# A change to a kernel

A Trainium2 kernel in Tile. Each change is traced through the code before it is run; then its result is given, and at the end why.

## The inputs

From the reference program:

~~~python
kernel_name = 'mk_cond_resid_d1_seqx_r4_8c6c49'
_drawn_inputs = setup_inputs
def setup_inputs(seed: int=0):
    np.random.seed(seed)
    _w = jnp.asarray
    def _rec_inputs():
        import jax
        import jax.numpy as jnp
        _rk = jax.random.key(seed)
        x = -0.0002928 + 1 * jax.random.normal(jax.random.fold_in(_rk, 1), (64, 64, 256), jnp.float32)
        _lenS = 64 - jax.random.randint(jax.random.fold_in(_rk, 7), (64,), 0, max(1, 64 // 4) + 1, jnp.int32)
        _lenS2 = 64 - jax.random.randint(jax.random.fold_in(_rk, 8), (64,), 0, max(1, 64 // 4) + 1, jnp.int32)
        cond_256 = -0.106481 + 1.03144 * jax.random.normal(jax.random.fold_in(_rk, 11), (64, 64), jnp.float32)
        return (x, cond_256)
    x, cond_256 = _rec_inputs()
    def _L0_cond_setup():
        import jax, jax.numpy as jnp
        import numpy as np
        TOP_K = 2
        EPS = 1e-06
        B, S, H, G, E, M = (2, 512, 256, 64, 8, 512)
        key = jax.random.key(seed)
        ks = jax.random.split(key, 16)
        s_h = 1.0 / np.sqrt(H)
        s_g = 1.0 / np.sqrt(G)
        s_m = 1.0 / np.sqrt(M)
        return {'x': jax.random.normal(ks[0], (B, S, H), jnp.float32), 'genre_embed': jax.random.normal(ks[1], (B, 1, G), jnp.float32), 'rms_w': jnp.ones((H,), jnp.float32), 'wg_W': jax.random.normal(ks[2], (H, E), jnp.float32) * s_h, 'wg_b': jnp.zeros((E,), jnp.float32), 'gg_W': jax.random.normal(ks[3], (G, E), jnp.float32) * s_g, 'gg_b': jnp.zeros((E,), jnp.float32), 'W1': jax.random.normal(ks[4], (E, H, M), jnp.float32) * s_h, 'b1': jnp.zeros((E, M), jnp.float32), 'W2': jax.random.normal(ks[5], (E, M, M), jnp.float32) * s_m, 'b2': jnp.zeros((E, M), jnp.float32), 'W3': jax.random.normal(ks[6], (E, M, H), jnp.float32) * s_m, 'b3': jnp.zeros((E, H), jnp.float32)}
    _L0_cond_all = _L0_cond_setup()
    _L0_cond_in = {k: v for k, v in _L0_cond_all.items() if k in ('rms_w', 'wg_W', 'wg_b', 'gg_W', 'gg_b', 'W1', 'b1', 'W2', 'b2', 'W3', 'b3')}
    del _L0_cond_all
    return {'x': x, 'cond_256': cond_256, 'L0_cond_rms_w': _L0_cond_in['rms_w'], 'L0_cond_wg_W': _L0_cond_in['wg_W'], 'L0_cond_wg_b': _L0_cond_in['wg_b'], 'L0_cond_gg_W': _L0_cond_in['gg_W'], 'L0_cond_gg_b': _L0_cond_in['gg_b'], 'L0_cond_W1': _L0_cond_in['W1'], 'L0_cond_b1': _L0_cond_in['b1'], 'L0_cond_W2': _L0_cond_in['W2'], 'L0_cond_b2': _L0_cond_in['b2'], 'L0_cond_W3': _L0_cond_in['W3'], 'L0_cond_b3': _L0_cond_in['b3']}
def setup_inputs(seed=0):
    import zlib
    import numpy as np
    out = dict(_drawn_inputs(seed))
    spreads = {'L0_cond_rms_w': (1.0, 0.2),
     'L0_cond_wg_b': (0.0, 0.1),
     'L0_cond_gg_b': (0.0, 0.1),
     'L0_cond_b1': (0.0, 0.32),
     'L0_cond_b2': (0.0, 0.1),
     'L0_cond_b3': (0.0, 0.1)}
    factors = {}
    for name, (base, spread) in spreads.items():
        noise = np.random.default_rng([zlib.crc32(name.encode()), seed]).standard_normal(out[name].shape)
        drawn = base * np.exp(spread * noise) if base else spread * noise
        out[name] = jnp.asarray(drawn.astype(out[name].dtype))
    for name, factor in factors.items():
        out[name] = (out[name] * factor).astype(out[name].dtype)
    return out
~~~

## The kernel

This version passes the check below. Parts that the changes do not touch are left out, as marked.

~~~python
from contextlib import ExitStack
import numpy as np
import concourse.bass as bass
import concourse.tile as tile
from concourse import mybir
from concourse.bass import ts
from concourse.masks import make_identity
from concourse._compat import with_exitstack
F32 = mybir.dt.float32
F16 = mybir.dt.float16
I32 = mybir.dt.int32
AF = mybir.ActivationFunctionType
ALU = mybir.AluOpType
AX = mybir.AxisListType
EPS = 1e-6
BIG = 3.0e38
SHAPES = [
    (5, 6, (16, 15, 14, 12, 11, 11, 10, 9)),
    (7, 2, (16, 16, 15, 12, 12, 12, 11, 10)),
    (6, 3, (16, 16, 16, 15, 14, 12, 12, 11)),
    (6, 4, (16, 16, 15, 12, 12, 12, 11, 10)),
    (7, 1, (16, 16, 16, 16, 14, 12, 12, 11)),
# ... lines 23 to 62 left out
):
    nc = tc.nc
    V = nc.vector
    P = 128
    B, S, H = x.shape
    G = cond.shape[1]
    E, _, M = W1.shape
    NT = B * S
    NI = NT // P
    TPB = 4
    NG = NI // TPB
    HC = H // P
    MC = M // P
    REP = P // B
    TOPK = 2
    NA = 8
    GA = NA // TPB
    NB = NI - NA
    BT = 128
    SQ = 32
    NPAIR = NT * TOPK
    NREST = (NPAIR - TOPK * BT + E * (BT - 1)) // BT
    NSURE = (NPAIR - E * BT) // BT
    NQ = (NSURE - 3 * E) // 4
    NP = (NSURE - E - 4 * NQ) // 2
    KN = 3
    NQT = min(q for q, _, _ in SHAPES)
    NS = len(SHAPES)
    RING = 3
    SLOTS = 4
    M2, HB = M // 2, MC // 2
    GC = 16
    NCH = TOPK * NI // GC
    xrows = x.rearrange("b s h -> (b s) h")
    orows = out.rearrange("b s h -> (b s) h")
    xr = xrows.rearrange("(p i) h -> p i h", p=P)
    our = orows.rearrange("(p i) h -> p i h", p=P)
    cwdA = tc.dram_tile([NT, E], F32, name="cwdA")
    cwdR = tc.dram_tile([NT, E], F32, name="cwdR")
    const = ctx.enter_context(tc.tile_pool(name="const", bufs=1))
    wall = ctx.enter_context(tc.tile_pool(name="wall", bufs=1))
    psum = ctx.enter_context(tc.tile_pool(name="psum", bufs=1, space=bass.MemoryType.PSUM))
    PB = [psum.tile([P, 512], F32, tag=f"pb{k}", name=f"pb{k}") for k in range(8)]
    def buf(pool, shape, name, dt=F32):
        return pool.tile(shape, dt, tag=name, name=name)
    rings = {}
    def ring(pool, shape, tag, bufs, b, dt=F32):
        if tag not in rings:
            rings[tag] = [buf(pool, shape, f"{tag}_{k}", dt) for k in range(bufs)]
        return rings[tag][b % bufs]
    rwT = const.tile([P, HC], F32, name="rwT")
    wg_in = const.tile([P, HC, E], F32, name="wg_in")
    cond_sb = const.tile([B, G], F32, name="cond_sb")
    gg_sb = const.tile([G + 2, E], F32, name="gg_sb")
    vecs = const.tile([2 * E * MC, P], F32, name="vecs")
    b3_sb = const.tile([P, E, H], F32, name="b3_sb")
    w1r = [wall.tile([P, HC, M], F32, name=f"w1r{k}") for k in range(RING)]
    w2a = wall.tile([P, E, MC, M], F32, name="w2a")
    w3r = [wall.tile([P, MC, H], F32, name=f"w3r{k}") for k in range(RING)]
    big = wall.tile([P, NG - GA, TPB, H], F32, name="big")
    bigf = big.rearrange("p j k h -> p (j k h)")
    hid = [wall.tile([P, MC, SLOTS * BT], F32, name=f"hid{k}") for k in range(2)]
    ident = const.tile([P, P], F32, name="ident")
    make_identity(nc, ident)
    nc.gpsimd.dma_start(cond_sb, cond)
    nc.gpsimd.dma_start(gg_sb[G : G + 1, :], gg_b.unsqueeze(0))
    nc.gpsimd.dma_start(gg_sb[G + 1 : G + 2, :], wg_b.unsqueeze(0))
    ones = const.tile([P, P], F32, name="ones")
    V.memset(ones, 1.0)
    ones16 = const.tile([P, P], F16, name="ones16")
    V.memset(ones16, 1.0)
    tri = const.tile([P, P], F16, name="tri")
    nc.gpsimd.affine_select(
        out=tri, in_=ones16, pattern=[[1, P]], compare_op=ALU.is_gt, fill=0.0, base=0, channel_multiplier=-1
    )
    ntri = const.tile([P, P], F16, name="ntri")
    V.memset(ntri, -1.0)
    nc.gpsimd.affine_select(
        out=ntri, in_=ntri, pattern=[[1, P]], compare_op=ALU.is_ge, fill=0.0, base=0, channel_multiplier=-1
    )
    fresh = const.tile([P, NB, E], F32, name="fresh")
    V.memset(fresh, 0.0)
    V.memset(fresh[:, :, 0:1], -BIG)
    iotx = const.tile([P, P, GC], F16, name="iotx")
    nc.gpsimd.iota(iotx, [[1, P], [0, GC]], base=0, channel_multiplier=0, allow_small_or_imprecise_dtypes=True)
    iot = const.tile([P, 1], F32, name="iot")
    nc.gpsimd.iota(iot, [[0, 1]], base=0, channel_multiplier=1, allow_small_or_imprecise_dtypes=True)
    KE = KN * E
    eidx = const.tile([P, E], F32, name="eidx")
    nc.gpsimd.iota(eidx, [[1, E]], base=0, channel_multiplier=0, allow_small_or_imprecise_dtypes=True)
    shp = const.tile([P, NS, E + 2], F32, name="shp")
    known = [
# ... lines 155 to 157 left out
    each = np.ascontiguousarray(np.broadcast_to(np.array(known, np.float32), (P, NS, E + 2)))
    nc.gpsimd.dma_start(shp, nc.inline_tensor(each, name="shapes").ap())
    whole = const.tile([P, GC, NREST], F16, name="whole")
    OFFA = NT // 2 - 4
    assert OFFA % NI >= NA
    toka = const.tile([P, NA], F32, name="toka")
    nc.gpsimd.iota(toka, [[1, NA]], base=-OFFA, channel_multiplier=NI, allow_small_or_imprecise_dtypes=True)
    both = const.tile([P, P // 2], F32, name="both")
    nc.gpsimd.tensor_tensor(both, ident[:, 0 : P // 2], ident[:, P // 2 : P], ALU.add)
    quad = const.tile([P, SQ], F32, name="quad")
    nc.gpsimd.tensor_tensor(quad, both[:, 0:SQ], both[:, SQ : 2 * SQ], ALU.add)
    idxA = const.tile([P, E], I32, name="idxA")
    idxR = const.tile([P, NREST], I32, name="idxR")
    ebt = const.tile([P, 1], I32, name="ebt")
    nex = const.tile([P, 1], I32, name="nex")
    vT = const.tile([P, 2, E, MC], F32, name="vT")
    xin = [big[:, j % (NG - GA)] for j in range(NG)]
    def load_x(j, n=1):
        k = j % (NG - GA)
        nc.sync.dma_start(
            big[:, k : k + n], xr[:, j * TPB : (j + n) * TPB, :].rearrange("p (j k) h -> p j k h", j=n)
        )
    gx = ctx.enter_context(tc.tile_pool(name="gx", bufs=1))
    def t2(name, n, dt=F32):
        return buf(gx, [P, n], name, dt)
    def t3(name, n):
        return buf(gx, [P, n, E], name)
    def te(name, dt=F32):
        return buf(gx, [P, E], name, dt)
# ... lines 187 to 196 left out
    TB = [PB[k] for k in (0, 1, 2, 5, 4)]
    def squares(i, eng):
        xi = xin[i // TPB][:, i % TPB, :]
        if eng == "A":
            nc.scalar.activation(sqs[eng], xi, AF.Square, accum_out=ss[:, i : i + 1])
        else:
            V.tensor_tensor_reduce(sqs[eng], xi, xi, 1.0, 0.0, ALU.mult, ALU.add, ss[:, i : i + 1])
    def turn(j, c, n, eng, bank):
        turn_pe(j, c, bank)
        turn_copy(n, eng, bank)
    def turn_pe(j, c, bank, ks=range(TPB)):
        for k in ks:
            nc.tensor.transpose(TB[bank][:, ts(k, P)], xin[j][:, k, ts(c, P)], ident)
    def turned(n):
        return hid[1 - n // 4][:, n % 4] if n < 8 else (qs[0] + mixA[2:])[n - 8]
    def turn_copy(n, eng, bank):
        tp, xTc = TB[bank], turned(n)
        if eng == "V":
            V.tensor_copy(xTc, tp)
        else:
            nc.scalar.copy(xTc, tp)
    def gates(c, bufs):
        for q, n in enumerate(bufs):
            nc.tensor.matmul(
                PB[3][32 * q : 32 * q + 32, :],
                lhsT=wg_sb[:, c, :],
                rhs=turned(n),
                start=c == 0,
                stop=c == HC - 1,
            )
    HT = TPB * P // 2
    def gates_2(bufs, bank, order):
        for q, c in order:
            for h in range(2):
                r = 32 * (2 * q + h)
                nc.tensor.matmul(
                    bank[r : r + 32, 0:HT],
                    lhsT=wg_sb[:, c, :],
                    rhs=turned(bufs[q][c])[:, ts(h, HT)],
                    start=c == 0,
                    stop=c == HC - 1,
                )
    def upright_2(dst):
        gtp = dst[:, 0:HT].rearrange("p (k r) -> p k r", k=2)
        for k in range(2):
            nc.tensor.transpose(gtp[:, k], gTs[:, ts(k, P)], ident)
        return gtp.rearrange("p k (q e) -> p q k e", q=4)[:, :, :, 0:E]
    def upright(bank):
        gtp = bank.rearrange("p (k r) -> p k r", k=TPB)
        for k in range(TPB):
            nc.tensor.transpose(gtp[:, k], gTs[:, ts(k, P)], ident)
        return gtp.rearrange("p k (q e) -> p q k e", q=TPB)[:, :, :, 0:E]
    def token_numbers():
        for h, b in ((0, -NT // 2), (1, 1)):
            nc.gpsimd.iota(
                tokw[ts(h, P // 2)],
                [[1, NI], [0, NREST]],
                base=b,
                channel_multiplier=NI,
                allow_small_or_imprecise_dtypes=True,
            )
    def busy(n):
        one = nc.const_aps.tensor(1.0, [P, P], F32)
        for _ in range(n):
            nc.tensor.matmul(PB[3][:, 0:P], lhsT=one, rhs=one, start=True, stop=True)
        nc.tensor.matmul(PB[3][:, 0 : P // 2], lhsT=one, rhs=one[:, 0 : P // 2], start=True, stop=True)
# ... lines 263 to 281 left out
        def over_e(self, t):
            return t.unsqueeze(2).to_broadcast([P, self.n, E])
        def over_i(self, t):
            return t.unsqueeze(1).to_broadcast([P, self.n, E])
        def along(self, t):
            return t.unsqueeze(2).to_broadcast([P, E, self.n])
# ... lines 288 to 343 left out
        def ranks(self):
            at = self.inc[:, 0 : 1 + E * self.n : self.n]
            nc.tensor.matmul(self.adj, lhsT=tri, rhs=at[:, 1:], start=True, stop=False)
            nc.tensor.matmul(self.adj, lhsT=ntri, rhs=at[:, 0:E], start=False, stop=True)
        def totals(self):
            at = self.inc[:, 0 : 1 + E * self.n : self.n]
            nc.tensor.matmul(self.tot, lhsT=ones16, rhs=at, start=True, stop=True)
        def pick(self, dst):
            V.tensor_tensor(self.pre, self.slot.unsqueeze(1).to_broadcast([P, TOPK, E, self.n]), self.ohe, ALU.mult)
            with nc.allow_low_precision(reason="one term of the sum is not 0, and ranks are exact"):
                V.tensor_reduce(dst, self.pre.rearrange("p k e i -> p k i e"), AX.X, ALU.add)
        def exps(self):
            nc.scalar.activation(self.w, self.w, AF.Exp)
            nc.scalar.activation(self.t["d2"], self.t["d2"], AF.Exp)
        def weights(self):
            den, d2 = self.t["den"], self.t["d2"]
            V.tensor_reduce(den, self.w, AX.X, ALU.add)
            V.reciprocal(den, den)
            V.tensor_tensor(d2, d2, den, ALU.mult)
        def spread(self, cwd, cw8, i0):
            by_token = [self.ohe[:, k].rearrange("p e i -> p i e") for k in range(TOPK)]
            nc.gpsimd.tensor_tensor(self.cw8, by_token[0], self.over_e(self.t["den"]), ALU.mult)
            nc.gpsimd.tensor_tensor(self.w, by_token[1], self.over_e(self.t["d2"]), ALU.mult)
            nc.gpsimd.tensor_tensor(self.cw8, self.cw8, self.w, ALU.add)
            nc.gpsimd.dma_start(cwd.rearrange("(p i) e -> p i e", p=P)[:, i0 : i0 + cw8.shape[1], :], cw8)
# ... lines 369 to 373 left out
    fills, loads, fetches, fetched = [], [], [], []
    def load_weights(e, parts=(0, 1, 2)):
        for k in parts:
            dst, src = (
                (w1r[e % RING], W1[e].rearrange("(p c) m -> p c m", c=HC)),
                (w2a[:, e], W2[e].rearrange("(c p) n -> p c n", p=P)),
                (w3r[e % RING], W3[e].rearrange("(c p) h -> p c h", p=P)),
            )[k]
            loads.append(nc.sync.dma_start(dst, src))
    left = [NA + i for i in (0, 1, 4, 5, 2, 3, 6, 7)] + list(range(NA + 8, NI))
    def some(n):
        for _ in range(n):
            squares(left.pop(0), "V")
    def first_part():
# ... lines 388 to 429 left out
        nc.tensor.transpose(cps, cond_sb, ident[:B, :B])
        pA.norm(True)
        nc.gpsimd.dma_start(cwdA.rearrange("(p i) e -> p i e", p=P)[:, NA:NI, :], cw8B[:, NA:NI, :])
        nc.scalar.copy(gTs[:, 0:HT], PB[3][:, 0:HT])
        nc.scalar.copy(condT[0:G], cps.unsqueeze(2).to_broadcast([G, B, REP]))
        turn_pe(GA, 0, 0)
        raw = upright_2(PB[4])
        nc.tensor.matmul(gps, lhsT=condT.rearrange("g b r -> g (b r)"), rhs=gg_sb, start=True, stop=True)
        chosen = pA.choose(raw, gps)
        next(chosen)
# ... lines 440 to 462 left out
        for _ in range(2):
            squares(left.pop(0), "A")
        V.scalar_tensor_tensor(
            pA.slot, pA.inc[:, 1:].rearrange("p (e i) -> p e i", e=E), -1.0, pA.along(pA.adj), ALU.add, ALU.add
# ... lines 467 to 469 left out
        GH = GC // 4
# ... lines 471 to 478 left out
                turn_pe(j0, 0, 3, [g0 // GH])
        pA.totals()
        turn_pe(j0, 0, 3, [TPB - 1])
        turn_copy(8, "A", 3)
        V.tensor_scalar(sa[:, 0:E], tabA, 0.0, float(NT), ALU.is_equal, ALU.mult)
        V.scalar_tensor_tensor(idxA, tabA, float(OFFA), sa[:, 0:E], ALU.add, ALU.add)
        V.tensor_copy(totA1, pA.tot)
        some(3)
    def other_loads():
        load_weights(1, (0,))
        tc.add_manual_dep(
            loads[2].ins,
            fetches[0].ins.name,
            mybir.DependencyInfo(mybir.DependencyClass.Sync, mybir.DependencyReason.DATA),
            reason="the first tile's rows go first",
        )
        load_weights(0, (2,))
        load_weights(1, (1,))
        load_weights(2, (0,))
        nc.sync.dma_start(b3_sb[:, 0:2], b3[0:2].unsqueeze(0).to_broadcast([P, 2, H]))
        load_weights(1, (2,))
        load_weights(2, (1,))
    def second_part():
        j0 = GA + 4
# ... lines 503 to 520 left out
    def third_part():
        nc.scalar.copy(gTs[:, 0:HT], PB[7][:, 0:HT])
        some(len(left))
    def last_upright():
        nc.scalar.copy(
            graw[:, NA + 4 * TPB : NI, :].rearrange("p (q k) e -> p q k e", q=4), upright_2(PB[6])
        )
    mms = []
    def table(n=TOPK * NI):
        while mms and mms[0][2] < n:
            lo, hi, g = mms.pop(0)
            nc.tensor.matmul(PB[7][:, 0:NREST], lhsT=lo, rhs=hi, start=(g == 0), stop=(g == TOPK * NI - 1))
    def rest():
        V.memset(pB.same[:, :, 0:1], 0.0)
        pB.norm(False)
        yield 2000
        for _ in pB.choose(None, ggate):
# ... lines 538 to 558 left out
        def across(t):
            return t.unsqueeze(1).to_broadcast([P, E, E])
        def down(t):
            return t.unsqueeze(2).to_broadcast([P, E, E])
# ... lines 563 to 667 left out
        LW, HW = P * GC // 2, NREST * GC // 2
# ... lines 669 to 688 left out
        V.scalar_tensor_tensor(sa, tab, float(NT // 2), sa, ALU.add, ALU.add)
        V.tensor_scalar(sb, tab, 0.0, float(NT), ALU.is_equal, ALU.mult)
        V.tensor_tensor(idxR, sa, sb, ALU.add)
        gather_unit(E)
# ... lines 693 to 697 left out
        V.scalar_tensor_tensor(nex, ia, fit, ib, ALU.mult, ALU.add)
        fetched.append(E)
        yield None
        pB.exps()
        yield 1000
        pB.weights()
        yield 800
        nc.gpsimd.tensor_copy(cw8B[:, 0:NA, :], pA.cw8)
        pB.spread(cwdR, cw8B, 0)
    run = ctx.enter_context(tc.tile_pool(name="run", bufs=1))
    ww, ex, cgs = {}, {}, {}
    adds = []
    def shapes():
        for k in range(NREST - NSURE + 1):
            b = 4 * NQ + 2 * NP
            arm = [(4 * i, 16) for i in range(NQ)] + [(4 * NQ + 2 * i, 8) for i in range(NP)]
            yield arm + [(b + i, 4) for i in range(NSURE + k - b)]
        for q, p, ws in SHAPES:
            arm = [(4 * i, 16) for i in range(q)]
            b = 4 * q + 2 * p
            for w in ws:
                arm.append((b, w))
                b += (w + 3) // 4
            yield arm + [(4 * q + 2 * i, 8) for i in range(p)]
    ARMS = list(shapes())
    plan = ARMS[0][0:NQT]
    def width(u):
        return BT if u < E else SQ * plan[u - E][1]
    def size(u):
        return (width(u) + BT - 1) // BT
    def paired(u):
        return size(u) > 1
    def tiles(u):
        b = u if u < E else E + plan[u - E][0]
        return list(range(b, b + size(u)))
    def turn_of(u, k):
        return (u if u < E else E + sum(size(v) for v in range(E, u))) + k
    def within(u, k):
        return slice(k * BT, min(k * BT + BT, width(u)))
    def slots(u):
        n = size(u)
        s0 = 0 if n > 2 else u * n % SLOTS
        return slice(s0, s0 + n)
    def index(b):
        return idxA[:, b : b + 1] if b < E else idxR[:, b - E : b - E + 1]
    def fetch(dst, src, b):
        return nc.gpsimd.indirect_dma_start(
            out=dst,
            out_offset=None,
            in_=src,
            in_offset=bass.IndirectOffsetOnAxis(ap=index(b), axis=0),
            bounds_check=NT - 1,
            oob_is_err=False,
        )
    xgE = buf(run, [P, max(SLOTS * H, NI * NREST // 2)], "xgE")
    tokw = xgE[:, 0 : NI * NREST // 2].bitcast(F16).rearrange("p (i t) -> p i t", i=NI)
    xgR = [
        xgE[:, 0 : SLOTS * H].rearrange("p (s h) -> p s h", h=H),
        bigf[:, NG * TPB * H - GA * TPB * H - SLOTS * H :].rearrange("p (s h) -> p s h", h=H),
    ]
    def gather(b):
        fetches.append(fetch(ring(run, [P, H], "xg", 3, b), xrows, b))
    def gather_unit(u):
        for k, b in enumerate(tiles(u)):
            fetches.append(fetch(xgR[u % 2][:, k], xrows, b))
    NCG = 16
    columns = {}
    cgR = buf(run, [P, NCG, E], "cg")
    def gather_cw(u):
        for k, b in enumerate(tiles(u)):
            cg = cgs[b] = cgR[:, turn_of(u, k) % NCG]
            columns[u] = fetch(cg, (cwdA if b < E else cwdR)[:, :], b)
    xT = buf(run, [P, HC, SLOTS, BT], "xT")
    shs = gTf.rearrange("p (s k f) -> p s k f", s=SLOTS, k=P // SQ)
    scr = [tc.dram_tile([SLOTS * P // SQ, P, HC * SQ], F32, name=f"scr{k}") for k in range(3)]
    def passing(u):
        return scr[u % 3][0 : len(tiles(u)) * P // SQ]
    def stow(u):
        nc.sync.dma_start(
            passing(u).rearrange("q r f -> r q f"),
            xgR[u % 2][:, 0 : size(u)].rearrange("r s (g f) -> r (s g) f", g=P // SQ),
        )
    def shuffle(u):
        nc.sync.dma_start(
            shs[:, slots(u)].rearrange("p s k f -> p s (k f)"),
            passing(u).rearrange("(s g) (b k) f -> (g b) s (k f)", g=P // SQ, b=SQ),
        )
    def transpose_x(u):
        bs, w, s0 = tiles(u), len(tiles(u)), slots(u).start
        if u > E:
            for k in range(w):
                V.transpose(
                    xT[:, :, s0 + k, :].rearrange("p c (b k) -> p k c b", b=SQ),
                    shs[:, s0 + k].rearrange("p k (a c) -> p k c a", a=SQ),
                )
            return
        if u < E:
            tps = [PB[4][:, c * BT : (c + 1) * BT] for c in range(HC)]
        else:
            tps = [PB[4], PB[7]]
        for c in range(HC):
            for k, b in enumerate(bs):
                g = ring(run, [P, H], "xg", 3, b) if u < E else xgR[u % 2][:, k]
                nc.tensor.transpose(tps[c][:, ts(k, BT)], g.rearrange("p (r c) -> p c r", c=HC)[:, c], ident)
            if u == E:
                (nc.scalar.copy if c else V.tensor_copy)(
                    xT[:, c, slots(u), :], tps[c].rearrange("p (s t) -> p s t", s=w)
                )
        if u < E:
            nc.scalar.copy(xT[:, :, s0, :], PB[4][:, 0 : HC * BT].rearrange("p (c t) -> p c t", c=HC))
    def arena(t, sizes):
        views, at = [], 0
        for n in sizes:
            views.append(t[:, at : at + n])
            at += n
        return views
# ... lines 814 to 826 left out
    UEA = [[PB[0], PB[1], PB[2]], [PB[4], PB[7], PB[3]]]
    def expert(u, engine):
        b = tiles(u)[0]
        _, (e,) = nc.values_load_multi_w_load_instructions(
            ebt[b - E : b - E + 1, 0:1],
            engines=[engine],
            min_val=0,
            max_val=E - 1,
            skip_runtime_bounds_check_because="a count of E - 1 comparisons",
        )
        return bass.ds(e, 1)
    QUEUES = {mybir.EngineType.SP: nc.sync, mybir.EngineType.Activation: nc.scalar}
    def stream_1(u, engine=mybir.EngineType.Activation):
        e = expert(u, engine)
        QUEUES[engine].dma_start(w1r[u % RING], W1[e].rearrange("e (p c) m -> p (e c) m", c=HC))
    def stream_3(u, engine=mybir.EngineType.Activation):
        e = expert(u, engine)
        QUEUES[engine].dma_start(w3r[u % RING], W3[e].rearrange("e (c p) h -> p (e c) h", p=P))
    def streams(u, end):
        if E < u + 2 < end:
            stream_1(u + 2)
        if E < u + 1 < end:
            stream_3(u + 1)
    def stage_1(u):
        if u < E:
            ww[u] = [w1r[u % RING], vT[:, :, u, :], w2a[:, u], w3r[u % RING]]
            return
        e = ex[u] = expert(u, mybir.EngineType.DVE)
        bb = ring(run, [P, 2, MC], "bb", 3, u)
        V.tensor_copy(bb.unsqueeze(2), vT[:, :, e])
        ww[u] = [w1r[u % RING], bb, st2, w3r[u % RING]]
    def stage_2(u):
        if u >= E:
            V.tensor_copy(st2, w2a[:, ex[u]].rearrange("p e c m -> p (e c) m"))
    def scales(u):
        for k, b in enumerate(tiles(u)):
            cw = ring(run, [P, 1], "cw", 8, turn_of(u, k))
            V.tensor_copy(cw, cgs[b][:, ex[u]])
            cgs[b] = cw
# ... lines 866 to 882 left out
    def scaled_onto(u, k, old):
        b = tiles(u)[k]
        cw = cgs.pop(b)
        bc = ring(run, [P, H], "bc", 4, turn_of(u, k))
        b3e = b3_sb[:, ex[u]].rearrange("p e h -> p (e h)")
        if old is None:
            V.tensor_scalar(bc, b3e, cw, None, ALU.mult)
        else:
            V.scalar_tensor_tensor(bc, b3e, cw, old, ALU.mult, ALU.add)
        ww[u][4][k] = (cw, bc)
    def layer1(u):
        w1, bb = ww[u][0:2]
        w = width(u)
        cols = xT[:, :, slots(u), :].rearrange("p c s t -> p c (s t)")
        for m in range(MC):
            ph = PB[m][:, 0:w]
            for c in range(HC):
                nc.tensor.matmul(
                    ph, lhsT=w1[:, c, ts(m, P)], rhs=cols[:, c, :], start=(c == 0), stop=(c == HC - 1)
                )
            nc.scalar.activation(hid[0][:, m, 0:w], ph, AF.Relu, bias=bb[:, 0, m : m + 1])
    def layer2(u, between=None):
        _, bb, w2 = ww[u][0:3]
        for n in range(MC):
            ph = PB[n][:, 2 * BT : 3 * BT]
            for m in range(MC):
                nc.tensor.matmul(
                    ph, lhsT=w2[:, m, ts(n, P)], rhs=hid[0][:, m, 0:BT], start=(m == 0), stop=(m == MC - 1)
                )
            nc.scalar.activation(hid[1][:, n, 0:BT], ph, AF.Relu, bias=bb[:, 1, n : n + 1])
            if between and n in between:
                between[n]()
    class Fast:
        def __init__(self, u, l):
            self.u, self.l, self.w = u, l, width(u) // 2
            self.U, self.X, self.A = (p[:, 0 : HB * self.w] for p in UEA[l])
            self.q = [self.tall(t[:, 0 : HB * self.w]) for t in qs[l]]
            self.k = (HC if l == 0 else MC) // 2
            mix = mixX if l == 0 else mixA
            self.t = [t[:, 0 : self.k * self.w].rearrange("p (c t) -> p c t", c=self.k) for t in mix]
        def tall(self, t):
            return t.rearrange("p (c t) -> p c t", c=HB)
        def src(self, i, j):
            c = slice(i * self.k, (i + 1) * self.k)
            if self.l:
                return hid[0][:, c, j * self.w : (j + 1) * self.w]
            i0 = slots(self.u).start * BT + j * self.w
            return xT[:, c].rearrange("p c s t -> p c (s t)")[:, :, i0 : i0 + self.w]
        def dst(self, i, j):
            return hid[self.l][:, i * HB : (i + 1) * HB, j * self.w : (j + 1) * self.w]
        def blocks(self):
            if self.l:
                return w22 + s2
            w1 = ww[self.u][0]
            n = HC // 2
            return [w1[:, 0:n, 0:M2], w1[:, n:HC, 0:M2], w1[:, n:HC, M2:M]] + s1
        def fold(self):
            a11, a12, a22, s1_, s2_, s3_, s4_ = self.blocks()
            if self.l:
                w2e = w2a[:, ex[self.u]].rearrange("p e c m -> p (e c) m")
                a21 = w2e[:, 0:HB, M2:M]
                yield
                V.tensor_copy(up2, w2e[:, :, 0:M2])
                yield
                V.tensor_copy(a22, w2e[:, HB:MC, M2:M])
            else:
                a21 = ww[self.u][0][:, 0 : HC // 2, M2:M]
            V.tensor_tensor(s1_, a21, a22, ALU.add)
            yield
            V.tensor_tensor(s2_, s1_, a11, ALU.subtract)
            yield
            V.tensor_tensor(s3_, a11, a21, ALU.subtract)
            yield
            V.tensor_tensor(s4_, a12, s2_, ALU.subtract)
            yield
        def copy_blocks(self, e, part):
            w2e = w2a[:, e].rearrange("p e c m -> p (e c) m")
            if part:
                nc.scalar.copy(a22, w2e[:, HB:MC, M2:M])
            else:
                nc.scalar.copy(up2, w2e[:, :, 0:M2])
        def sum_of(self, k):
            w2e = w2a[:, ex[self.u]].rearrange("p e c m -> p (e c) m")
            a11, a12, a21, a22 = w2e[:, 0:HB, 0:M2], w2e[:, HB:MC, 0:M2], w2e[:, 0:HB, M2:M], w2e[:, HB:MC, M2:M]
            x, y, op = {
                1: (a21, a22, ALU.add),
                2: (s2[0], a11, ALU.subtract),
                3: (a11, a21, ALU.subtract),
                4: (a12, s2[1], ALU.subtract),
            }[k]
            V.tensor_tensor(s2[k - 1], x, y, op)
        def mix(self, k):
            t, b = self.t, self.src
            d, x, y = ((0, b(0, 1), b(0, 0)), (1, b(1, 1), t[0]), (2, b(1, 1), b(0, 1)), (3, b(1, 0), t[1]))[k - 1]
            V.tensor_tensor(t[d], x, y, ALU.subtract)
# ... lines 978 to 1001 left out
        def c11(self):
            V.tensor_tensor(self.dst(0, 0), self.tall(self.A), self.q[0], ALU.add)
        def c12(self):
            V.tensor_tensor(self.dst(0, 1), self.tall(self.X), self.q[1], ALU.add)
        def c22(self):
            V.tensor_tensor(self.dst(1, 1), self.tall(self.U), self.q[2], ALU.add)
        def relu(self, n, out, src):
            nc.scalar.activation(out, src, AF.Relu, bias=ww[self.u][1][:, self.l, n : n + 1])
        def r1(self):
            for n in range(HB):
                x = hid[self.l][:, n, 0 : 2 * self.w]
                self.relu(n, x, x)
        def r22(self):
            for n in range(HB):
                x = self.dst(1, 1)[:, n]
                self.relu(HB + n, x, x)
        def r21(self):
            for n in range(HB):
                self.relu(HB + n, self.dst(1, 0)[:, n], self.tall(self.U)[:, n])
    ys = buf(run, [P, SLOTS, H], "ys")
    def y_of(u, k):
        if E - 2 <= u < E:
            return ring(run, [P, H], "xg", 3, u + 2)
        return ys[:, slots(u).start + k]
    class Wide:
        def __init__(self, u):
            self.u, h2 = u, H // 2
            w3 = ww[u][3]
            self.a = [[hid[1][:, ts(i, HB), ts(j, 2 * BT)] for j in range(2)] for i in range(2)]
            self.b = [[w3[:, ts(i, HB), ts(j, h2)] for j in range(2)] for i in range(2)]
            self.s = [t.rearrange("p (c t) -> p c t", c=HB) for t in mixA]
            homes = [graw.rearrange("p i e -> p (i e)"), cw8B.rearrange("p i e -> p (i e)")]
            homes += [t.rearrange("p k m -> p (k m)") for t in (pB.oh, pB.pr)]
            self.t = [t[:, 0 : HB * h2].rearrange("p (c h) -> p c h", c=HB) for t in homes]
            self.U, self.X, self.A = (PB[k][:, 0:H] for k in (5, 6, 3))
            self.q = [t[:, 0:H] for t in qs[1]]
        def fold(self):
            (b11, b12), (b21, b22), t = *self.b, self.t
            V.tensor_tensor(t[0], b12, b11, ALU.subtract)
            V.tensor_tensor(t[1], b22, t[0], ALU.subtract)
            V.tensor_tensor(t[2], b22, b12, ALU.subtract)
            V.tensor_tensor(t[3], b21, t[1], ALU.subtract)
        def mix(self, k):
            (a11, a21), (a12, a22), s = *self.a, self.s
            x, y, op = {
                1: (a21, a22, ALU.add),
                2: (s[0], a11, ALU.subtract),
                3: (a11, a21, ALU.subtract),
                4: (a12, s[1], ALU.subtract),
            }[k]
            V.tensor_tensor(s[k - 1], x, y, op)
        def p(self, k):
            (a11, a21), (a12, a22), s = *self.a, self.s
            (b11, b12), (b21, b22), t = *self.b, self.t
            bank, a, b, new = {
                1: (self.U, a11, b11, True),
                2: (self.A, a12, b21, True),
                3: (self.X, s[3], b22, False),
                4: (self.U, a22, t[3], False),
                5: (self.X, s[0], t[0], True),
                6: (self.U, s[1], t[1], False),
                7: (self.U, s[2], t[2], False),
            }[k]
            for j in range(2):
                for c in range(HB):
                    nc.tensor.matmul(
                        bank[:, ts(j, H // 2)],
                        lhsT=a[:, c, ts(j, P)],
                        rhs=b[:, c],
                        start=new and j == 0 and c == 0,
                        stop=j == 1 and c == HB - 1,
                        skip_group_check=True,
                    )
            if k in (1, 5, 6):
                nc.scalar.copy(self.q[(1, 6, 5).index(k)], self.X if k == 5 else self.U)
        def y(self, j, i):
            return ys[:, 2 * j : 2 * j + 2, ts(i, H // 2)]
        def c(self, j, i):
            bank, q = {(0, 0): (self.A, 0), (0, 1): (self.X, 1), (1, 1): (self.U, 2), (1, 0): (self.U, None)}[j, i]
            src = bank.rearrange("p (k h) -> p k h", k=2)
            if q is None:
                nc.scalar.copy(self.y(j, i), src)
            else:
                V.tensor_tensor(self.y(j, i), src, self.q[q].rearrange("p (k h) -> p k h", k=2), ALU.add)
    def sums(u, k):
        bank, part = {1: (u % 2, 0), 4: (k // 2, k % 2)}.get(size(u), (k % 2, k // 2))
        return PB[5 + bank][:, ts(part, H)]
    def layer3(u, which=None, order=range(MC)):
        w3 = ww[u][3]
        for k in which or range(size(u)):
            for i, n in enumerate(order):
                cols = within(u, k)
                nc.tensor.matmul(
                    sums(u, k)[0 : cols.stop - cols.start], lhsT=hid[1][:, n, cols], rhs=w3[:, n, :], start=(i == 0), stop=(i == MC - 1)
                )
    def layer3_of(u, ns):
        w3 = ww[u][3]
        for n in ns:
            nc.tensor.matmul(
                sums(u, 0)[0:BT], lhsT=hid[1][:, n, 0:BT], rhs=w3[:, n, :], start=(n == 0), stop=(n == MC - 1)
            )
    def rows(u, k):
        cols = within(u, k)
        return cols.stop - cols.start
    def narrow(u, k):
        return size(u) == 3 and k == 2 and rows(u, k) <= 2 * SQ
    def parts_of(u, k):
        w3, cols, n = ww[u][3], within(u, k), rows(u, k)
        apart = P // n
        for c in range(MC):
# ... lines 1112 to 1114 left out
                lhsT=hid[1][:, c, cols],
                rhs=w3[:, c, :],
                start=(c < apart),
                stop=(c >= MC - apart),
            )
        nc.scalar.copy(y_of(u, k), sums(u, k))
    def joined(u, k):
        n = rows(u, k)
        nc.tensor.matmul(sums(u, k)[0:n], lhsT=(quad if n == SQ else both), rhs=y_of(u, k), start=True, stop=True)
    def give(u, which=None, summed=False, written=False):
        bs, cws = tiles(u), ww[u][4]
        if u not in given:
            given[u] = 0
            adds.append([])
        for k in which or range(size(u)):
            b = bs[k]
            cw, bc = cws[k]
            n = within(u, k).stop - k * BT
            y = y_of(u, k)
            src = y if summed else sums(u, k)
            V.scalar_tensor_tensor(y[0:n], src[0:n], cw[0:n], bc[0:n], ALU.mult, ALU.add)
            add = nc.gpsimd.indirect_dma_start(
                out=orows,
                out_offset=bass.IndirectOffsetOnAxis(ap=index(b)[0:n], axis=0),
                in_=y[0:n],
                in_offset=None,
                bounds_check=NT - 1,
                oob_is_err=False,
                **({} if written else {"compute_op": ALU.add}),
            )
            if reads and not written:
                tc.declare_no_dep(add.ins, reads[0].ins, reason="the tiles of a unit are of one expert: no token twice")
            if b < E:
                for f in fills[1:]:
                    tc.declare_no_dep(add.ins, f.ins, reason="the first E tiles hold tokens of the first part alone")
            behind = list(adds[-2]) if len(adds) > 1 else [fills[0]]
            if b >= E and not behind_fills:
                behind += fills[1:]
                behind_fills.append(b)
            for a in adds[-1]:
                tc.declare_no_dep(add.ins, a.ins, reason="the tiles of a unit are of one expert: no token twice")
            for a in behind:
                tc.add_manual_dep(
                    add.ins,
                    a.ins.name,
                    mybir.DependencyInfo(mybir.DependencyClass.Sync, mybir.DependencyReason.DATA),
                    reason="a token's row is read and written back",
                )
            adds[-1].append(add)
            given[u] += 1
        if given[u] == len(bs):
            ww.pop(u)
    given = {}
    reads = []
    behind_fills = []
    NF = 4
    def head_step(u, more):
        if u + 3 < E:
            gather(u + 3)
        for k in range(3 * u, min(3 * u + 3, E)):
            gather_cw(k)
        table(GC * (NCH - 1) * (u == E - 2))
        layer1(u)
        if u == 0:
            load_weights(u + RING, (0,))
            fills.append(nc.sync.dma_start(our[:, 0:NA, :], xr[:, 0:NA, :]))
            load_weights(u + RING - 1, (2,))
            load_weights(u + RING, (1,))
# ... lines 1183 to 1188 left out
        else:
            transpose_x(u + 1)
            stage_1(u + 1)
            if u == E - 2:
                while not fetched:
                    more(1000000)
            elif u != 2:
# ... lines 1196 to 1214 left out
            scaled(0, "A")
        if u == E - 2:
            stream_3(E, mybir.EngineType.SP)
            fill(1)
            stream_1(E + 1, mybir.EngineType.SP)
            stow(E + 1)
            shuffle(E + 1)
            give(u - 2)
        if u >= 1 and u != E - 3:
            give(u - 1)
        if u == E - 3:
            stream_1(E, mybir.EngineType.SP)
            fill(0)
    def fill(k):
        i = NA + k * (NB // NF)
        f = nc.sync.dma_start(our[:, i : i + NB // NF, :], xr[:, i : i + NB // NF, :])
        for a in sum(adds, []):
            tc.declare_no_dep(f.ins, a.ins, reason="the first E tiles hold tokens of the first part alone")
        if k == NF - 1:
            tc.add_manual_dep(
                f.ins,
                columns[E].ins.name,
                mybir.DependencyInfo(mybir.DependencyClass.Sync, mybir.DependencyReason.DATA),
                reason="the weight columns of the first unit go first",
            )
        fills.append(f)
    def fetches_of(u, last):
        far = E + 1 < u + 2 < last
        if far:
            gather_unit(u + 2)
            stow(u + 2)
        return far
    def step(u, last):
        far = fetches_of(u, last)
        if u == last:
            old = xgR[u % 2][:, 0]
            reads.append(fetch(old, orows, tiles(u - 1)[0]))
        if u < last:
            layer1(u)
            if u >= E:
                streams(u, last)
            stage_2(u)
        if u + 1 < last:
            gather_cw(u + 1)
        if u - 1 >= E:
            scales(u - 1)
        if u < last:
            scaled(u - 1)
        if u + 1 < last:
            stage_1(u + 1)
            if u + 1 > E:
                transpose_x(u + 1)
        folds = iter(())
        if u == E - 1:
# ... lines 1269 to 1275 left out
        if u == last:
            ww[u - 1].append({})
            for k in reversed(range(size(u - 1))):
                scaled_onto(u - 1, k, None if k else old)
                layer3(u - 1, [k], (2, 3, 0, 1) if 2 * k * BT >= width(u - 1) else range(MC))
                give(u - 1, [k], written=k == 0)
            reads.clear()
            return
        layer3(u - 1)
        if u == E - 1:
            stream_1(E + 2, mybir.EngineType.SP)
            stream_3(E + 1, mybir.EngineType.SP)
            fill(2)
        give(u - 1)
        for _ in folds:
            pass
    def step_fast(u, last):
        if u == E:
            transpose_x(u)
        far = fetches_of(u, last)
        follows = u + 1 < last
        if follows:
            gather_cw(u + 1)
        if u == E:
            fill(3)
        f, g = Fast(u, 0), Fast(u, 1)
        staged = g.fold()
        fast_next = follows and paired(u + 1)
        nf = Fast(u + 1, 0) if fast_next else None
        n = size(u - 1)
        if u == E:
            scaled(u - 1, "A")
            layer3_of(u - 1, range(HB))
            f.p(1)
# ... lines 1310 to 1326 left out
            g.mix(1)
            give(u - 1)
            g.mix(2)
            g.mix(3)
# ... lines 1331 to 1334 left out
        elif size(u - 1) == SLOTS:
# ... lines 1336 to 1339 left out
            before.r22()
            e = expert(u, mybir.EngineType.Activation)
            g.copy_blocks(e, 0)
            for k in (1, 2, 3):
# ... lines 1344 to 1391 left out
        else:
# ... lines 1393 to 1441 left out
            for k in thin:
                joined(u - 1, k)
            if last_ and not thin:
                layer3(u - 1, last_)
            g.mix(4)
            if last_:
                give(u - 1, last_)
        if follows:
            transpose_x(u + 1)
# ... lines 1451 to 1458 left out
        g.p(7)
        if not fast_next:
            g.c22()
            g.r22()
# ... lines 1463 to 1467 left out
    def steps(u0, u1, last):
        for u in range(u0, u1):
            if u < last and paired(u):
                step_fast(u, last)
            else:
                step(u, last)
                if u < last:
                    layer2(u)
            if u == last - 2:
                nc.gpsimd.drain()
    CUT = E + NQT - 2
    ENGS = (
        mybir.EngineType.SP,
        mybir.EngineType.PE,
        mybir.EngineType.DVE,
        mybir.EngineType.Activation,
        mybir.EngineType.Pool,
    )
    with tc.manual_schedule():
# ... lines 1487 to 1491 left out
        gather(2)
        pA.spread(cwdA, pA.cw8, 0)
        other = rest()
        def routing(ns):
            while ns > 0:
                c = next(other, None)
                if c is None:
                    break
                ns -= c
# ... lines 1501 to 1505 left out
        for u in range(E - 1, CUT):
            if u == CUT - 2:
                _, (arm,) = nc.values_load_multi_w_load_instructions(
                    nex[0:1, 0:1],
                    min_val=0,
                    max_val=len(ARMS) - 1,
                    skip_runtime_bounds_check_because="the number of a shape of the tail",
                )
            elif u == CUT - 1:
                tc.switch_hint({e: arm for e in ENGS}, len(ARMS), "tail")
            steps(u, u + 1, E + NQT + 1)
    kept = (ww, ex, cgs, given)
    state = [{k: list(v) if isinstance(v, list) else v for k, v in d.items()} for d in kept]
    done = [list(a) for a in adds]
    for k in tc.Switch(arm, len(ARMS), hint="tail"):
        for d, old in zip(kept, state):
            d.clear()
            d.update({b: list(v) if isinstance(v, list) else v for b, v in old.items()})
        adds[:] = [list(a) for a in done]
        plan[:] = ARMS[k]
        last = E + len(plan)
        with tc.manual_schedule():
            steps(CUT, last + 1, last)
_INS = [
# ... lines 1530 to 1532 left out
_OUTS = [((64, 64, 256), "float32")]
def kernel(**inputs):
    import numpy as _np
    import concourse.bacc as _bacc
    import concourse.tile as _tile
    from concourse import mybir as _mybir
    from concourse.bass_utils import run_bass_kernel_spmd as _run
    nc = _bacc.Bacc("TRN2", target_bir_lowering=False, num_devices=1)
    arrays, args = {}, []
    for name in _INS:
        a = _np.ascontiguousarray(inputs[name])
        arrays[f"in_{name}_dram"] = a
        args.append(nc.dram_tensor(f"in_{name}_dram", a.shape, _mybir.dt.from_np(a.dtype), kind="ExternalInput").ap())
    for i, (shape, dtype) in enumerate(_OUTS):
        dt = _mybir.dt.from_np(_np.dtype(dtype))
        args.append(nc.dram_tensor(f"out_{i}_dram", shape, dt, kind="ExternalOutput").ap())
    with _tile.TileContext(nc) as tc:
        kernel_body(tc, *args)
    r = _run(nc, [arrays], core_ids=[0])
    got = tuple(r.results[0][f"out_{i}_dram"] for i in range(len(_OUTS)))
    return got[0]
~~~

## The check

Each version is built for the chip and then run in the instruction-level simulator with its race detector on. The run must end, and the outputs must be finite and agree with the reference within bounds. A version can fail by a data race, a semaphore race, a deadlock, NaN or inf, wrong values, a read of memory that it has not written, or a refusal by the build. The simulator fills memory that was never written with NaN and refuses most reads of bytes that still belong to an earlier tile. Tile gives a tile its slot at its first write; tiles of one tag take their slots in the order in which the code first writes them, while other ready work may be reordered; a deadlock over slots is found when the kernel is built. The race detector takes semaphore waits and drains, with what follows from them, as order. Queue order serves between TensorE's matmuls and transposes, except in the row-tile case below; on another engine it does not order a compute instruction's write after an earlier compute instruction's read, whatever the distance. It also counts as data races, when nothing orders them, two engines on one PSUM bank and 32-partition quadrant, reads included; two matmuls from different row tiles of one tiling mode into one bank and quadrant; and two Pool instructions in which different Q7 cores both read or both write the same 16 partitions, the cores being counted from each operand's start partition. A wait on an engine's compute instruction covers its earlier compute instructions. Most reads of SBUF or PSUM bytes last written under another tensor's name are refused, padding included.

## Change 1, to the kernel above

~~~diff
--- before.py
+++ after.py
@@ -170,6 +170,7 @@
     idxR = const.tile([P, NREST], I32, name="idxR")
     ebt = const.tile([P, 1], I32, name="ebt")
     nex = const.tile([P, 1], I32, name="nex")
+    shut = const.tile([P, 1], F32, name="shut")
     vT = const.tile([P, 2, E, MC], F32, name="vT")
     xin = [big[:, j % (NG - GA)] for j in range(NG)]
     def load_x(j, n=1):
@@ -485,12 +486,13 @@
         V.tensor_copy(totA1, pA.tot)
         some(3)
     def other_loads():
+        sent = nc.gpsimd.memset(shut, 0.0)
         load_weights(1, (0,))
         tc.add_manual_dep(
             loads[2].ins,
-            fetches[0].ins.name,
+            sent.ins.name,
             mybir.DependencyInfo(mybir.DependencyClass.Sync, mybir.DependencyReason.DATA),
-            reason="the first tile's rows go first",
+            reason="the first tile's rows are asked for first",
         )
         load_weights(0, (2,))
         load_weights(1, (1,))
@@ -761,12 +763,11 @@
         for k, b in enumerate(tiles(u)):
             fetches.append(fetch(xgR[u % 2][:, k], xrows, b))
     NCG = 16
-    columns = {}
     cgR = buf(run, [P, NCG, E], "cg")
     def gather_cw(u):
         for k, b in enumerate(tiles(u)):
             cg = cgs[b] = cgR[:, turn_of(u, k) % NCG]
-            columns[u] = fetch(cg, (cwdA if b < E else cwdR)[:, :], b)
+            fetch(cg, (cwdA if b < E else cwdR)[:, :], b)
     xT = buf(run, [P, HC, SLOTS, BT], "xT")
     shs = gTf.rearrange("p (s k f) -> p s k f", s=SLOTS, k=P // SQ)
     scr = [tc.dram_tile([SLOTS * P // SQ, P, HC * SQ], F32, name=f"scr{k}") for k in range(3)]
@@ -1121,11 +1122,9 @@
     def joined(u, k):
         n = rows(u, k)
         nc.tensor.matmul(sums(u, k)[0:n], lhsT=(quad if n == SQ else both), rhs=y_of(u, k), start=True, stop=True)
-    def give(u, which=None, summed=False, written=False):
+    def give(u, which=None, summed=False, written=False, held=None):
         bs, cws = tiles(u), ww[u][4]
-        if u not in given:
-            given[u] = 0
-            adds.append([])
+        given.setdefault(u, 0)
         for k in which or range(size(u)):
             b = bs[k]
             cw, bc = cws[k]
@@ -1133,38 +1132,47 @@
             y = y_of(u, k)
             src = y if summed else sums(u, k)
             V.scalar_tensor_tensor(y[0:n], src[0:n], cw[0:n], bc[0:n], ALU.mult, ALU.add)
-            add = nc.gpsimd.indirect_dma_start(
-                out=orows,
-                out_offset=bass.IndirectOffsetOnAxis(ap=index(b)[0:n], axis=0),
-                in_=y[0:n],
-                in_offset=None,
-                bounds_check=NT - 1,
-                oob_is_err=False,
-                **({} if written else {"compute_op": ALU.add}),
-            )
-            if reads and not written:
-                tc.declare_no_dep(add.ins, reads[0].ins, reason="the tiles of a unit are of one expert: no token twice")
-            if b < E:
-                for f in fills[1:]:
-                    tc.declare_no_dep(add.ins, f.ins, reason="the first E tiles hold tokens of the first part alone")
-            behind = list(adds[-2]) if len(adds) > 1 else [fills[0]]
-            if b >= E and not behind_fills:
-                behind += fills[1:]
-                behind_fills.append(b)
-            for a in adds[-1]:
-                tc.declare_no_dep(add.ins, a.ins, reason="the tiles of a unit are of one expert: no token twice")
-            for a in behind:
-                tc.add_manual_dep(
-                    add.ins,
-                    a.ins.name,
-                    mybir.DependencyInfo(mybir.DependencyClass.Sync, mybir.DependencyReason.DATA),
-                    reason="a token's row is read and written back",
-                )
-            adds[-1].append(add)
+            if held is None:
+                send(u, b, y, n, written)
+            else:
+                held.append((u, b, y, n, written))
             given[u] += 1
         if given[u] == len(bs):
             ww.pop(u)
+    def send(u, b, y, n, written):
+        if u not in opened:
+            opened.append(u)
+            adds.append([])
+        add = nc.gpsimd.indirect_dma_start(
+            out=orows,
+            out_offset=bass.IndirectOffsetOnAxis(ap=index(b)[0:n], axis=0),
+            in_=y[0:n],
+            in_offset=None,
+            bounds_check=NT - 1,
+            oob_is_err=False,
+            **({} if written else {"compute_op": ALU.add}),
+        )
+        if reads and not written:
+            tc.declare_no_dep(add.ins, reads[0].ins, reason="the tiles of a unit are of one expert: no token twice")
+        if b < E:
+            for f in fills[1:]:
+                tc.declare_no_dep(add.ins, f.ins, reason="the first E tiles hold tokens of the first part alone")
+        behind = list(adds[-2]) if len(adds) > 1 else [fills[0]]
+        if b >= E and not behind_fills:
+            behind += fills[1:]
+            behind_fills.append(b)
+        for a in adds[-1]:
+            tc.declare_no_dep(add.ins, a.ins, reason="the tiles of a unit are of one expert: no token twice")
+        for a in behind:
+            tc.add_manual_dep(
+                add.ins,
+                a.ins.name,
+                mybir.DependencyInfo(mybir.DependencyClass.Sync, mybir.DependencyReason.DATA),
+                reason="a token's row is read and written back",
+            )
+        adds[-1].append(add)
     given = {}
+    opened, held = [], []
     reads = []
     behind_fills = []
     NF = 4
@@ -1221,7 +1229,7 @@
             shuffle(E + 1)
             give(u - 2)
         if u >= 1 and u != E - 3:
-            give(u - 1)
+            give(u - 1, held=held if u == E - 2 else None)
         if u == E - 3:
             stream_1(E, mybir.EngineType.SP)
             fill(0)
@@ -1230,13 +1238,6 @@
         f = nc.sync.dma_start(our[:, i : i + NB // NF, :], xr[:, i : i + NB // NF, :])
         for a in sum(adds, []):
             tc.declare_no_dep(f.ins, a.ins, reason="the first E tiles hold tokens of the first part alone")
-        if k == NF - 1:
-            tc.add_manual_dep(
-                f.ins,
-                columns[E].ins.name,
-                mybir.DependencyInfo(mybir.DependencyClass.Sync, mybir.DependencyReason.DATA),
-                reason="the weight columns of the first unit go first",
-            )
         fills.append(f)
     def fetches_of(u, last):
         far = E + 1 < u + 2 < last
@@ -1256,6 +1257,8 @@
             stage_2(u)
         if u + 1 < last:
             gather_cw(u + 1)
+        while held:
+            send(*held.pop(0))
         if u - 1 >= E:
             scales(u - 1)
         if u < last:
@@ -1286,18 +1289,20 @@
             stream_1(E + 2, mybir.EngineType.SP)
             stream_3(E + 1, mybir.EngineType.SP)
             fill(2)
-        give(u - 1)
+        give(u - 1, held=held if u == E - 1 else None)
         for _ in folds:
             pass
     def step_fast(u, last):
         if u == E:
             transpose_x(u)
         far = fetches_of(u, last)
+        if u == E:
+            fill(3)
+        while held:
+            send(*held.pop(0))
         follows = u + 1 < last
         if follows:
             gather_cw(u + 1)
-        if u == E:
-            fill(3)
         f, g = Fast(u, 0), Fast(u, 1)
         staged = g.fold()
         fast_next = follows and paired(u + 1)
~~~

### Trace

1. Diff, in order.
 - `shut`: a new [P,1] F32 const tile.
 - `other_loads`: a Pool memset of `shut`; `loads[2]` now waits on it instead of `fetches[0]`.
 - `gather_cw`: the `columns` dict goes; the fetches into `cgR` stay.
 - `give`: a `held` argument; `given.setdefault` replaces the `if u not in given` block that also did `adds.append([])`.
 - `send`: a new function with the scatter-add to `orows` and its edges; its guard is `if u not in opened`.
 - `opened, held = [], []`: new lists.
 - `head_step`: unit E-3's scatter is held at u = E-2.
 - `fill`: the edge of the last fill to `columns[E]` goes.
 - `step`: flushes `held` after `gather_cw(u + 1)`; holds unit E-2's scatter at u = E-1.
 - `step_fast`: `fill(3)` and the flush move ahead of `gather_cw`.

2. The memset. `shut` has one writer and no reader; a Pool memset into SBUF is legal, and 4 bytes per partition, padded to 32, is small growth. The old edge gave its reason as "the first tile's rows go first", a priority. Does `w1r[1]`, or whichever tile `loads[2]` fills, need that edge? The load reads weights and `fetches[0]` reads `xrows`; they share no bytes, so the edge protected no data. Whether a Pool neighbour of the memset starts at partition 64, as the second iota of `token_numbers` does, is not printed, since that call site is left out; nothing rests on it here.

3. `columns`. Its only reader was the removed block in `fill`. That edge kept `fill(3)` behind the weight columns, while `fill(3)` writes `our` and the columns land in `cgR`. They share no bytes either. The order of `fill(3)` before the adds of the later tiles comes from `behind += fills[1:]`, tested in step 5.

4. Held buffers, E = 8. Is a `y` overwritten between `give` and its `send`?
 - Unit 5: `y_of(5, 0)` is `ys[:, 1]`, written in `head_step(6)` and sent in `step(7)`. Between them come `layer1(7)` and `gather_cw(8)` in the printed lines, with no write to `ys`.
 - Unit 6: `y_of` is ring "xg" at (6+2) % 3 = 2. Tile 5 used that slot and was transposed before. Unit 7's `y` takes (7+2) % 3 = 0. Tile 7 sits in slot 1. The send comes near the top of `step_fast(8)`, with slot 2 untouched.
 The values survive, and the tracked read of `y` still follows the Vector write.

5. Order of sends and fills in the head. Unit 4 is sent in `head_step(6)`, unit 5 in `step(7)`, unit 6 in `step_fast(8)` before `give(7)`. So `adds` still grows 4, 5, 6, 7, and `behind = list(adds[-2])` is the previous unit's list. Unit 6 goes after `fill(3)` now; b = 6 < E, so it declares no dependency on `fills[1:]`, and those fills cover columns NA onward, which the stated reason excludes for the first E tiles. The first b >= E is unit 8's, in `step_fast(9)`; by then `fills[1:]` holds all four. This part closes.

6. Deadlock at the new place. On Pool in `step_fast(8)` the order is `gather_unit(10)`, add of unit 6, `gather_cw(9)`. The gather waits for reads of `xgR[0]` by `transpose_x(8)`, issued earlier; the add waits for unit 5's add and a Vector result from `step(7)`. Everything awaited is earlier in the code, so no cycle appears.

7. Python state across the tail arms. The code saves `kept = (ww, ex, cgs, given)` and `done = [list(a) for a in adds]`, and each pass of `for k in tc.Switch(arm, len(ARMS), hint="tail")` restores the four dicts and `adds[:]`. Formerly the test `u not in given` was restored with them. The new test uses `opened`, which is in neither. What does the second arm see?

8. Sizes: NT = 64·64 = 4096, NPAIR = 8192, NSURE = (8192 - 1024)/128 = 56, NREST = (8192 - 256 + 1016)//128 = 69. NQ = (56 - 24)//4 = 8 and NP = (56 - 8 - 32)//2 = 8. Arm 0 then has 8 quads, 8 pairs and 8 singles: 24 units, last = 32. Emitting arm 0 runs `steps(CUT, 33, 32)`, and each give in it appends its unit, CUT-1 to 31, to `opened`.

9. Arm 1: `adds` goes back to `done`, whose last list is unit CUT-2's. `give(CUT-1)` calls `send`; CUT-1 is in `opened`, so no list is appended. `adds[-1]` is still CUT-2's list, so `for a in adds[-1]` declares no dependency between units CUT-1 and CUT-2, and `behind` is CUT-3's list. The add joins CUT-2's list. Unit CUT finds the same, and so on through unit 31: every scatter of that arm is declared independent of all those before it in the arm and of CUT-2's. The printed shapes give 19 or so units, fewer than 24, so their arms append no list at all.

10. Does something else order these scatters? Writing `ys` waits for the earlier add's read of that slot. For quads, slot k of unit u follows slot k of u-1. Pairs use `u * n % SLOTS`, so neighbours alternate 0-1 and 2-3 and share none; singles rotate over four. Issue on one Pool queue is no help: the Trainium skill's DMA page says two DMAs through one engine are not ordered, and that another write landing between an accumulate's read and its write is lost. With TOPK = 2 a token lies in tiles of two experts, so the reason "no token twice" is false across units of different experts.

11. Could arm 0 be the one that runs? It holds exactly 56 tiles. With each expert's tiles beyond its first 128 tokens rounded up, 56 in all needs every expert's count to be a multiple of 128, which drawn gates will hardly give. Any other arm carries the fault.

12. Weighing: the held buffers, fills and queue order in the head close. The unreset `opened` removes the edges between accumulating scatters of different units in every arm but the first, leaving read-modify-writes of `orows` unordered. A race report is expected before any comparison of values; on a chip sums could be lost.

Verdict before the run: it fails with a data race (chance of passing: 4 in 100).

### Result

The version failed with a data race.

~~~text
RaceCondition: Single-core race (core 0)
READ(out_0_dram) without proper synchronization with prior op WRITE(out_0_dram) that updates DMASW7_49 to 368, but this READ only waited on DMASW7_49 >= 352. Both are SDMA packets (numbered per (queue, engine) ring, over the whole run, in the order their producers registered them): prior is packet #159 on SWDGE queue 0 (qPoolDynamic) engine 0; current is packet #166 on SWDGE queue 0 (qPoolDynamic) engine 15: different SDMA engines of one queue, and nothing but a waited semaphore orders packets across engines. Remedy: wait the earlier DMA's semaphore before issuing the later one, or keep every  [cut]
Prior Instruction I-45611 :  PL DMACopy wait:S[DVE_49]>=700 out=[dt.float32@out_0_dram_set:[[256, 4096], [1, 256]]] in=[dt.float32@ys_193_set+512:[[1024, 96], [1, 256]], dt.int32@idxR_128_set+49:[[69, 96], [1, 1]], R[Pool_val_4095_45609]] queue=qPoolDynamic mode=Copy oob_is_err=False cce_op=AluOpType.add single_packet=False ant_dge_precooked=False  update:S[DMASW7_49]+=16
Current Instruction I-45745 :  PL DMACopy wait:S[DVE_49]>=726 out=[dt.float32@out_0_dram_set:[[256, 4096], [1, 256]]] in=[dt.float32@ys_193_set+256:[[1024, 128], [1, 256]], dt.int32@idxR_128_set+51:[[69, 128], [1, 1]], R[Pool_val_4095_45743]] queue=qPoolDynamic mode=Copy oob_is_err=False cce_op=AluOpType.add single_packet=False ant_dge_precooked=False  update:S[DMASW6_49]+=16
~~~

## Trying a fix

Step 9 found this fault. I-45611 adds `idxR` column 49 (96 rows), I-45745 column 51; both columns occur so in the first printed shape, as units 17 and 18. `opened` still held both from arm 0. It must be restored per arm, like `given`; `held` is empty by then.

~~~diff
--- before.py
+++ after.py
@@ -1142,5 +1142,5 @@
     def send(u, b, y, n, written):
         if u not in opened:
-            opened.append(u)
+            opened[u] = True
             adds.append([])
         add = nc.gpsimd.indirect_dma_start(
@@ -1173,5 +1173,5 @@
         adds[-1].append(add)
     given = {}
-    opened, held = [], []
+    opened, held = {}, []
     reads = []
     behind_fills = []
@@ -1520,5 +1520,5 @@
                 tc.switch_hint({e: arm for e in ENGS}, len(ARMS), "tail")
             steps(u, u + 1, E + NQT + 1)
-    kept = (ww, ex, cgs, given)
+    kept = (ww, ex, cgs, given, opened)
     state = [{k: list(v) if isinstance(v, list) else v for k, v in d.items()} for d in kept]
     done = [list(a) for a in adds]
~~~

With `opened` a dict in `kept`, each arm starts from the units sent before the switch, so every tail unit opens its own list and waits on the previous unit's adds, as in the passing version. No tile, instruction or space is added. What remains is a second fault in the moved head sends, the fills or the removed edges; steps 2 to 6 close those on the printed lines, and left-out lines carry the small risk. Chance of passing: 90 in 100.

The patched version passed the check.

The run confirms that restoring `opened` removes the report and that the check finds no second fault behind it; nothing was run on a chip. The patch cures the fault: each arm gets its lists and edges back. It adds no more order than the passing version had between units, and gives up no part of the change. The moved sends, the early `fill(3)` and the dropped edges passed in one run; none of them was run apart. The printed lines show no other place to mend.

## Why change 1 failed

The rule comes from the code: `send` opens a list per unit, and `behind = list(adds[-2])` orders a unit's adds after the previous unit's. That holds only while the record of opened units and `adds` agree. Before the change the test read `given`, which is in `kept` and so was put back for each arm together with `adds`.

A chip could be harmed: the Trainium skill's DMA page says that an accumulate loses another write landing between its read and its write, and nothing orders the engines (not run).

The trace in hindsight. Steps 7 to 10 decided it. The counts 69, 56, 8, 8, 8 and 24 recompute. Step 9 is false in one place: "every scatter of that arm" of arm 1. That arm has 25 units, so unit 32 is not in `opened`, appends a list and is ordered behind the others. Step 12 overstates in the same way: in the later arms with 8 quads, the units that no earlier arm has opened keep their edges. The printed shapes give 19, 17, 17, 18 and 16 units, so those do append none. Step 11 rested on a judgement about the drawn gates; the add of 96 rows shows that another arm ran, since the tail units of arm 0 have whole tiles of 128. The pass of the patched version settles for that check that the moved sends, the dropped edges and the early `fill(3)` are not reported.

To carry over. When a change adds a Python record that decides which dependency edges are emitted, and the code emitted for one `tc.Switch` arm alters it before the next arm is emitted, check that the record is saved and restored with the other state of each arm.
